# A change to a kernel

A Trainium2 kernel in raw Bass. Each change is traced through the code before it is run; then its result is given, and at the end why.

## The inputs

From the reference program:

~~~python
kernel_name = 'mk_gnn_ffn_d1_gnn_r8_49a7ac'
~~~

The reference program's inputs, by name, type and shape:

~~~text
x: float32 [6250, 256]
src: int32 [200000]
dst: int32 [200000]
L0_gnn_W1: float32 [256, 256]
L0_gnn_a_src1: float32 [4, 64]
L0_gnn_a_dst1: float32 [4, 64]
L0_gnn_b1: float32 [256]
L0_gnn_W2: float32 [256, 256]
L0_gnn_a_src2: float32 [4, 64]
L0_gnn_a_dst2: float32 [4, 64]
L0_gnn_b2: float32 [256]
L0_ffn_Wr: float32 [256, 8]
L0_ffn_br: float32 [8]
L0_ffn_ln_g: float32 [8, 256]
L0_ffn_ln_b: float32 [8, 256]
L0_ffn_W1: float32 [8, 256, 1024]
L0_ffn_b1: float32 [8, 1024]
L0_ffn_W2: float32 [8, 1024, 256]
L0_ffn_b2: float32 [8, 256]
~~~

## The kernel

This version passes the check below. Parts that the changes do not touch are left out, as marked.

~~~python
from contextlib import ExitStack
import concourse.bass as bass
from concourse import mybir
F32 = mybir.dt.float32
BF16 = mybir.dt.bfloat16
F16 = mybir.dt.float16
I32 = mybir.dt.int32
ALU = mybir.AluOpType
ACT = mybir.ActivationFunctionType
AX = mybir.AxisListType
P = 128
N_NODES = 6250
D = 256
HEADS = 4
C = D // HEADS
ROW = D + HEADS
N_EDGES = 200000
EXPERTS = 8
HID = 1024
EPS = 1e-5
SLOPE = 0.2
NB = -(-N_NODES // P)
TAIL = N_NODES - (NB - 1) * P
NPAD = NB * P
DIRS = 2
EP = 125
ECOLS = N_EDGES // EP
CHUNKS = 4
CC = ECOLS // CHUNKS
GC = 5
NG = CC // GC
ITEMS = -(-(EP * CC + NB * (P - 1)) // P)
ITEMS += -ITEMS % 8
N_ITEMS = DIRS * CHUNKS * ITEMS
PACK = 4
ACC_BITS = 7
# ... lines 37 to 40 left out
class Count:
    def __init__(self, sem, eng):
        self.sem, self.eng, self.n = sem, eng, 0
    def mark(self, ins):
        ins.then_inc(self.sem, 1)
        self.n = self.n + 1
    def link(self, ins):
        self.mark(ins)
        self.eng.wait_ge(self.sem, self.n)
def after(eng, sem, value):
    if not isinstance(value, int) or value > 0:
        eng.wait_ge(sem, value)
class Scope(ExitStack):
    def __init__(self, nc, stage):
        super().__init__()
        self.nc, self.stage = nc, stage
    def sb(self, name, shape, dt):
        return self.enter_context(self.nc.sbuf_tensor(f"{self.stage}_{name}", shape, dt))
    def ps(self, name, shape, dt=F32):
        return self.enter_context(self.nc.psum_tensor(f"{self.stage}_{name}", shape, dt))
    def sem(self, name):
        return self.enter_context(self.nc.semaphore(f"{self.stage}_{name}"))
# ... lines 63 to 81 left out
        def _(pool):
            nc.gpsimd.iota(row_i[:], [[1, 512]], base=0, channel_multiplier=0).then_inc(iota_done, 1)
            nc.gpsimd.iota(col_i[:], [[0, 1]], base=0, channel_multiplier=1).then_inc(iota_done, 1)
# ... lines 85 to 98 left out
def sort_edges(nc, s, k, edges):
# ... lines 100 to 102 left out
    BLOCKS = CC // (2 * GC)
    RING = 4
    with Scope(nc, "sort") as t:
# ... lines 106 to 145 left out
        acc_pair = t.sb("acc_pair", [1, ITEMS // PACK, PACK // 2], I32)
        small = t.ps("small", [P, 512])
        bucket_tot = small[0:NB, 64:64 + P]
        group_base, bucket_end = small[0:NG, 256:256 + NB], small[0:NB, 448:450]
        rank = [t.ps(f"rank{i}", [EP, 2 * GC, NB]) for i in range(2)]
        got_a = t.ps("got_a", [P, ITEMS])
        got_b = t.ps("got_b", [P, ITEMS])
        bucket_row = t.ps("bucket_row", [P, ITEMS])
        column_tot = bucket_row[0:NG, 0:GC * NB].rearrange("p (c b) -> p c b", c=GC)
        tgt_landed, src_landed = t.sem("tgt_landed"), t.sem("src_landed")
# ... lines 156 to 165 left out
        with nc.Block() as block:
            @block.sync
            def _(sp):
                for n in range(DIRS * CHUNKS):
                    r, q = divmod(n, CHUNKS)
                    by = [edges[x, :].rearrange("(p c) -> p c", p=EP) for x in (1 - r, r)]
                    if n:
                        sp.wait_ge(ids_used, n)
                    sp.dma_start(tgt[:], by[0][:, q * CC:(q + 1) * CC]).then_inc(tgt_landed, 16)
                    sp.dma_start(src[:], by[1][:, q * CC:(q + 1) * CC]).then_inc(src_landed, 16)
            @block.vector
            def _(dve):
# ... lines 178 to 232 left out
                    def pair(i):
                        for u in range(2):
                            dve.wait_ge(rank_made, i * 2 + (n * BLOCKS + u + 1))
                            v.tensor_tensor(chosen[:, u], rank[u][:],
                                            in_bucket[:, bass.ds(i * (4 * GC) + u * 2 * GC, 2 * GC), :],
                                            ALU.mult).then_inc(rank_read, 1)
                        dve.wait_ge(rank_read, i * 2 + (n * BLOCKS + 2))
                        v.tensor_reduce(slot[:, bass.ds(i * (4 * GC), 4 * GC)],
                                        chosen[:].rearrange("p u c b -> p (u c) b"), AX.X,
                                        ALU.add).then_inc(slots_picked, 1)
# ... lines 243 to 252 left out
                def put_column(c, at, wait):
                    if wait is not None:
                        dve.wait_ge(puts_used, wait)
                    part, item = part_f[:, bass.ds(c, 1)], item_f[:, bass.ds(c, 1)]
                    v.tensor_scalar(put_a[:, at], k.row16[0:EP, 0:P], part, load_a[:, bass.ds(c, 1)],
                                    ALU.is_equal, ALU.mult)
                    v.tensor_scalar(put_b[:, at], k.row16[0:EP, 0:P], part, load_b[:, bass.ds(c, 1)],
                                    ALU.is_equal, ALU.mult)
                    v.tensor_scalar(put_item[:, at], k.row16[0:EP, 0:ITEMS], item, None,
                                    ALU.is_equal).then_inc(puts_made, 1)
                def put_columns(n):
                    for u in range(RING):
                        put_column(u, u, n * CC - RING + u + 1 if n else None)
                    with dve.Fori(1, CC // RING) as i:
                        for u in range(RING):
                            put_column(i * RING + u, u, i * RING + (n * CC - RING + u + 1))
                def unpack_items(n):
                    at = slice(n * ITEMS, (n + 1) * ITEMS)
                    dve.wait_ge(puts_used, (n + 1) * CC)
                    steps.link(v.tensor_copy(moved_i[:], got_a[:]))
                    v.tensor_scalar(moved_lo[:], moved_i[:], 255, None, ALU.bitwise_and)
                    steps.link(v.tensor_scalar(moved_hi[:], moved_i[:], 8, None, ALU.arith_shift_right))
                    v.tensor_scalar(k.target[:, at], moved_lo[:], -1.0, None, ALU.add)
                    steps.link(v.scalar_tensor_tensor(out=src_f[:], in0=moved_hi[:], scalar=1024.0,
                                                      in1=got_b[:], op0=ALU.mult, op1=ALU.add))
                    v.tensor_scalar(k.src_row[:, at], src_f[:], float(n // CHUNKS * NPAD), None, ALU.add)
                for n in range(DIRS * CHUNKS):
# ... lines 280 to 283 left out
                    unpack_items(n)
            @block.tensor
            def _(pe):
                mm = nc.tensor.matmul
                def count_groups(n):
                    def group(g, first, last):
                        return mm(column_tot, window[:, bass.ds(g * -1 + (NG - 1), NG)],
                                  in_bucket[:, bass.ds(g * GC, GC), :], start=first, stop=last)
                    pe.wait_ge(hot_made, n + 1)
                    group(0, True, False)
                    with pe.Fori(1, NG - 1) as g:
                        group(g, False, False)
                    group(NG - 1, False, True).then_inc(totals_made, 1)
                def bases(n):
                    pe.wait_ge(totals_read, n + 1)
                    mm(bucket_tot, totals[:], k.ones[0:NG, :], start=True, stop=True).then_inc(fill_made, 1)
                    pe.wait_ge(items_made, n + 1)
                    mm(group_base, k.below[0:NG, 0:NG], totals[:], start=True, stop=False)
                    mm(group_base, items[:, 0:NG], k.below_items[0:NB, 0:NB], start=False, stop=True)
                    mm(bucket_end, k.upto[0:NB, 0:NB], items[:, 0:2], start=True,
                       stop=True).then_inc(base_made, 1)
                    pe.wait_ge(ends_read, n + 1)
                    mm(bucket_row[0:1, :], k.ones_bf[0:NB, 0:1], past_end[:], start=True,
                       stop=True).then_inc(buckets_made, 1)
                    pe.wait_ge(diag_made, n + 1)
# ... lines 309 to 323 left out
                def ranks(n):
                    for u in range(2):
                        rank_block(0, u)
                    with pe.Fori(1, BLOCKS // 2) as i:
                        for u in range(2):
                            pe.wait_ge(rank_read, i * 2 + (n * BLOCKS + u - 1))
                            rank_block(i, u)
                def move(c, at, n, first=False, last=False):
                    pe.wait_ge(puts_made, c + (n * CC + 1))
                    mm(got_a[:], put_a[:, at], put_item[:, at], start=first, stop=last)
                    mm(got_b[:], put_b[:, at], put_item[:, at], start=first, stop=last).then_inc(puts_used, 1)
# ... lines 335 to 345 left out
def leaky(v, out, x):
    return v.scalar_tensor_tensor(out=out, in0=x, scalar=SLOPE, in1=x, op0=ALU.mult, op1=ALU.max)
def moments(nc, steps, stats, mean, tmp):
    v = nc.vector
    v.tensor_tensor(mean, stats[:, :, 1], stats[:, :, 4], ALU.add)
    steps.link(v.tensor_tensor(tmp, stats[:, :, 1], stats[:, :, 4], ALU.subtract))
    v.tensor_scalar(mean, mean, 0.5, None, ALU.mult)
    steps.link(v.scalar_tensor_tensor(out=tmp, in0=tmp, scalar=D / 4, in1=tmp, op0=ALU.mult, op1=ALU.mult))
    steps.link(v.tensor_tensor(tmp, tmp, stats[:, :, 2], ALU.add))
    steps.link(v.tensor_tensor(tmp, tmp, stats[:, :, 5], ALU.add))
    return v.tensor_scalar(tmp, tmp, 1.0 / D, EPS, ALU.mult, ALU.add)
def node_tables(nc, s, k, x, weights, table):
    k.acc = s.sb("acc", [P, DIRS * NB, ROW], F32)
    k.pieces = s.sb("pieces", [P, DIRS * NB, 2 * HEADS, 3], BF16)
    WIDE = ROW + HEADS
    with Scope(nc, "nodes") as t:
# ... lines 362 to 364 left out
        prod = t.sb("prod", [P, D], F32)
        stats = t.sb("stats", [P, NB, 6], F32)
        mean = t.sb("mean", [P, NB], F32)
        tmp = t.sb("tmp", [P, NB], F32)
        std = t.sb("std", [P, NB], F32)
        rstd = t.sb("rstd", [P, NB], F32)
        xn = t.sb("xn", [P, 2, D], F32)
        xt = t.sb("xt", [P, 2, 2, P], F32)
        logit_t = t.sb("logit_t", [P, DIRS * NB, HEADS], F32)
        tops = t.sb("tops", [P, DIRS, HEADS], F32)
        bound0 = t.sb("bound0", [P, DIRS, HEADS], F32)
        z = t.sb("z", [P, DIRS * NB, HEADS], F32)
        bound = t.sb("bound", [P, DIRS * NB, HEADS], F32)
        turned = [t.ps(f"turned{i}", [P, 2, P]) for i in range(2)]
        hs = [[t.ps(f"hs{i}{r}", [P, WIDE]) for r in range(DIRS)] for i in range(2)]
        XG = 7
        x_landed = [t.sem(f"x_landed{i}") for i in range(NB // XG + 1)]
        w_landed, a_landed = t.sem("w_landed"), t.sem("a_landed")
        node_steps = t.sem("node_steps")
        stats_made = t.sem("stats_made")
        var_made, std_made = t.sem("var_made"), t.sem("std_made")
        normed, turned_made, turned_read = t.sem("normed"), t.sem("turned_made"), t.sem("turned_read")
        h_made, h0_read, h1_read = t.sem("h_made"), t.sem("h0_read"), t.sem("h1_read")
        w_made, table_written = t.sem("w_made"), t.sem("table_written")
        tops_made, bound_made = t.sem("tops_made"), t.sem("bound_made")
        z_made, p_made, acc_started = t.sem("z_made"), t.sem("p_made"), t.sem("acc_started")
        pad_cleared = t.sem("pad_cleared")
        FULL = NB - 1
        with nc.Block() as block:
            @block.sync
            def _(sp):
                for r in range(DIRS):
                    sp.dma_start(w[:, r, :, 0:D], weights[r][0].rearrange("(k p) n -> p k n", p=P)).then_inc(w_landed, 16)
                    for y in range(2):
                        row = weights[r][1 + y].rearrange("(o h) c -> o (h c)", o=1)
                        sp.dma_start(a[:, r, y, :], row.to_broadcast([P, D])).then_inc(a_landed, 16)
                for i in range(NB // XG + 1):
                    if i * XG < FULL:
                        end = min((i + 1) * XG, FULL)
                        sp.dma_start(xs[:, i * XG:end, :], x[i * XG * P:end * P, :].rearrange(
                            "(b p) n -> p b n", p=P)).then_inc(x_landed[i], 16)
                sp.wait_ge(pad_cleared, 1)
                sp.dma_start(xs[0:TAIL, FULL, :], x[FULL * P:N_NODES, :]).then_inc(x_landed[NB // XG], 16)
                for r in range(DIRS):
                    sp.wait_ge((h0_read, h1_read)[r], NB)
                    sp.dma_start(table[r * NPAD:(r + 1) * NPAD, :].rearrange("(b p) n -> p b n", p=P),
                                 k.acc[:, r * NB:(r + 1) * NB, :]).then_inc(table_written, 16)
                sp.wait_ge(table_written, 16 * DIRS)
            @block.gpsimd
            def _(pool):
                pool.wait_ge(tops_made, 1)
                nc.gpsimd.partition_all_reduce(bound0[:].rearrange("p r h -> p (r h)"),
                                               tops[:].rearrange("p r h -> p (r h)"), P,
                                               bass.bass_isa.ReduceOp.max).then_inc(bound_made, 1)
            @block.vector
            def _(dve):
                v = nc.vector
                steps = Count(node_steps, dve)
                v.memset(xs[:, FULL, :], 0.0).then_inc(pad_cleared, 1)
                dve.wait_ge(w_landed, 16 * DIRS)
                dve.wait_ge(a_landed, 16 * 2 * DIRS)
                for r in range(DIRS):
                    for kt in range(2):
                        for y in range(2):
                            steps.link(v.tensor_tensor(prod[:], w[:, r, kt, 0:D], a[:, r, y, :], ALU.mult))
                            v.tensor_reduce(w[:, r, kt, D + y * HEADS:D + (y + 1) * HEADS],
                                            prod[:].rearrange("p (h c) -> p h c", h=HEADS),
                                            AX.X, ALU.add).then_inc(w_made, 1)
                            dve.wait_ge(w_made, (r * 2 + kt) * 2 + y + 1)
                for i in range(NB // XG + 1):
                    dve.wait_ge(x_landed[i], 16)
                with dve.Fori(0, NB) as i:
                    v.bn_stats(stats[:, bass.ds(i, 1), :].rearrange("p o n -> p (o n)"),
                               xs[:, bass.ds(i, 1), :].rearrange("p o n -> p (o n)")).then_inc(stats_made, 1)
                dve.wait_ge(stats_made, NB)
                moments(nc, steps, stats, mean[:], tmp[:]).then_inc(var_made, 1)
                dve.wait_ge(std_made, 1)
                steps.link(v.reciprocal(rstd[:], std[:]))
                def normalise(m, u):
                    after(dve, turned_made, m - 1)
                    v.tensor_scalar(xn[:, u], xs[:, bass.ds(m, 1), :].rearrange("p o n -> p (o n)"),
                                    mean[:, bass.ds(m, 1)], rstd[:, bass.ds(m, 1)],
                                    ALU.subtract, ALU.mult).then_inc(normed, 1)
                def keep_h0(m, u):
                    dve.wait_ge(h_made, m + 1)
                    v.tensor_copy(logit_t[:, bass.ds(m, 1), :].rearrange("p o h -> p (o h)"),
                                  hs[u][0][:, ROW:WIDE])
                    v.tensor_copy(k.acc[:, bass.ds(m, 1), :].rearrange("p o n -> p (o n)"),
                                  hs[u][0][:, 0:ROW]).then_inc(h0_read, 1)
                normalise(0, 0)
                normalise(1, 1)
                keep_h0(0, 0)
                with dve.Fori(1, FULL // 2) as i:
                    for u in range(2):
                        normalise(i * 2 + u, u)
                        keep_h0(i * 2 + (u - 1), (u + 1) % 2)
                normalise(FULL, 0)
                keep_h0(FULL - 1, 1)
                keep_h0(FULL, 0)
                dve.wait_ge(h0_read, NB)
                dve.wait_ge(h1_read, NB)
                for r in range(DIRS):
                    last = v.tensor_reduce(tops[:, r, :], k.acc[:, r * NB:r * NB + FULL, D:ROW].rearrange(
                        "p b h -> p h b"), AX.X, ALU.max)
                steps.link(last)
                for r in range(DIRS):
                    last = v.tensor_tensor(tops[0:TAIL, r, :], tops[0:TAIL, r, :],
                                           k.acc[0:TAIL, r * NB + FULL, D:ROW], ALU.max)
                last.then_inc(tops_made, 1)
                dve.wait_ge(bound_made, 1)
                for r in range(DIRS):
                    at = slice(r * NB, (r + 1) * NB)
                    last = v.tensor_tensor(bound[:, at, :], logit_t[:, at, :],
                                           bound0[:, r:r + 1, :].to_broadcast([P, NB, HEADS]), ALU.add)
                steps.link(v.tensor_tensor(z[:], logit_t[:], k.acc[:, :, D:ROW], ALU.add))
                leaky(v, bound[:], bound[:])
                steps.link(leaky(v, z[:], z[:]))
                v.tensor_tensor(z[:], z[:], bound[:], ALU.subtract).then_inc(z_made, 1)
                for y, of in enumerate((logit_t, bound)):
                    for piece in range(3):
                        part = k.pieces[:, :, y * HEADS:(y + 1) * HEADS, piece]
                        steps.link(v.tensor_copy(part, of[:]))
                        if piece < 2:
                            steps.link(v.tensor_tensor(of[:], of[:], part, ALU.subtract))
                dve.wait_ge(p_made, 1)
                dve.wait_ge(table_written, 16 * DIRS)
                for r in range(DIRS):
                    at = slice(r * NB, (r + 1) * NB)
                    h = k.acc[:, at, 0:D].rearrange("p b (h c) -> p b h c", h=HEADS)
                    v.tensor_tensor(h, h, z[:, at, :].unsqueeze(3).to_broadcast([P, NB, HEADS, C]), ALU.mult)
                v.tensor_copy(k.acc[:, :, D:ROW], z[:])
            @block.scalar
            def _(act):
                act.wait_ge(var_made, 1)
                nc.scalar.activation(std[:], tmp[:], ACT.Sqrt).then_inc(std_made, 1)
                def keep_h1(m, u):
                    act.wait_ge(h_made, m + 1)
                    nc.scalar.copy(logit_t[:, bass.ds(m + NB, 1), :].rearrange("p o h -> p (o h)"),
                                   hs[u][1][:, ROW:WIDE])
                    nc.scalar.copy(k.acc[:, bass.ds(m + NB, 1), :].rearrange("p o n -> p (o n)"),
                                   hs[u][1][:, 0:ROW]).then_inc(h1_read, 1)
                def keep_turned(m, u):
                    act.wait_ge(turned_made, m + 1)
                    after(act, h_made, m - 1)
                    nc.scalar.copy(xt[:, u], turned[u][:]).then_inc(turned_read, 1)
                keep_turned(0, 0)
                keep_turned(1, 1)
                keep_h1(0, 0)
                with act.Fori(1, FULL // 2) as i:
                    for u in range(2):
                        keep_turned(i * 2 + u, u)
                        keep_h1(i * 2 + (u - 1), (u + 1) % 2)
                keep_turned(FULL, 0)
                keep_h1(FULL - 1, 1)
                keep_h1(FULL, 0)
                act.wait_ge(z_made, 1)
                nc.scalar.activation(z[:], z[:], ACT.Exp).then_inc(p_made, 1)
            @block.tensor
            def _(pe):
                def turn(m, u):
                    pe.wait_ge(normed, m + 1)
                    after(pe, turned_read, m - 1)
                    for kt in range(2):
                        last = nc.tensor.transpose(turned[u][:, kt, :], xn[:, u, kt * P:(kt + 1) * P],
                                                   k.ident[:])
                    last.then_inc(turned_made, 1)
                def product(m, u):
                    pe.wait_ge(turned_read, m + 1)
                    after(pe, h0_read, m - 1)
                    after(pe, h1_read, m - 1)
                    for r in range(DIRS):
                        for kt in range(2):
                            last = nc.tensor.matmul(hs[u][r][:], xt[:, u, kt, :], w[:, r, kt, :],
                                                    start=kt == 0, stop=kt == 1)
                    last.then_inc(h_made, 1)
                pe.wait_ge(w_made, DIRS * 4)
                turn(0, 0)
                turn(1, 1)
                product(0, 0)
                with pe.Fori(1, FULL // 2) as i:
                    for u in range(2):
                        turn(i * 2 + u, u)
                        product(i * 2 + (u - 1), (u + 1) % 2)
                turn(FULL, 0)
                product(FULL - 1, 1)
                product(FULL, 0)
def edge_sums(nc, s, k, table):
    J = PACK
    R = 8
    STEPS = N_ITEMS // J
    assert N_ITEMS % (J * R) == 0
    with Scope(nc, "edges") as t:
        rows = t.sb("rows", [P, R, J, ROW], F32)
        idx = t.sb("idx", [P, R, J], I32)
        hot = t.sb("hot", [P, R, J, P], F32)
        hot_t = t.sb("hot_t", [P, 2, J, P], BF16)
        logit = t.sb("logit", [P, 2, J, 2 * HEADS], F32)
        z = t.sb("z_edge", [P, 2, J, HEADS], F32)
        lz = t.sb("lz", [P, 2, J, HEADS], F32)
        turned = [t.ps(f"turned_hot{i}", [P, J, P]) for i in range(2)]
        found = t.ps("found", [P, J, 2 * HEADS, 3])
        sums = [t.ps(f"sums{j}", [P, ROW]) for j in range(J)]
        idx_made, pool_gate = t.sem("idx_made"), t.sem("pool_gate")
        gathered = [t.sem(f"gathered{i}") for i in range(R)]
        hot_made, turned_made, turned_read = t.sem("hot_made"), t.sem("hot_turned"), t.sem("hot_kept")
        found_made, found_read = t.sem("found_made"), t.sem("found_read")
        z_made, p_made, weighed = t.sem("z_made"), t.sem("p_made"), t.sem("weighed")
        summed, added = t.sem("summed"), t.sem("added")
        edge_steps = t.sem("edge_steps")
        LINKS = 2
        with nc.Block() as block:
            def loop(eng, step):
                for n in range(R):
                    step(n, n, 0)
                with eng.Fori(1, STEPS // R - 1) as i:
                    for u in range(R):
                        step(i * R + u, u, i)
                for n in range(STEPS - R, STEPS):
                    step(n, n % R, n // R)
            def comes(n):
                return not isinstance(n, int) or n < STEPS
            def item_accs(eng, n):
                return eng.value_load(k.item_acc[0:1, bass.ds(n, 1)], min_val=0,
                                      max_val=(1 << PACK * ACC_BITS) - 1)
            def item_acc(accs, j):
                return nc.s_assert_within(
                    accs >> j * ACC_BITS & (1 << ACC_BITS) - 1, 0, DIRS * NB - 1,
                    skip_runtime_bounds_check_because="sort_edges keeps every number below DIRS * NB")
            @block.gpsimd
            def _(pool):
                def step(n, u, i):
                    pool.wait_ge(idx_made, n + 1)
                    after(pool, summed, (n - (R - 1)) * J)
                    pool.sem_inc(pool_gate, 1)
                    for j in range(J):
                        nc.gpsimd.indirect_dma_start(
                            out=rows[:, u, j, :], out_offset=None, in_=table,
                            in_offset=bass.IndirectOffsetOnAxis(ap=idx[:, u, j:j + 1], axis=0),
                        ).then_inc(gathered[u], 16)
                loop(pool, step)
            @block.scalar
            def _(act):
                def copy_idx(n, u):
                    nc.scalar.copy(idx[:, u, :], k.src_row[:, bass.ds(n * J, J)]).then_inc(idx_made, 1)
                def keep_turned(n, u):
                    act.wait_ge(turned_made, n + 1)
                    after(act, found_made, n - 1)
                    nc.scalar.copy(hot_t[:, u % 2], turned[u % 2][:]).then_inc(turned_read, 1)
                def weights(n, u):
                    act.wait_ge(z_made, n + 1)
                    nc.scalar.activation(rows[:, u % R, :, D:ROW], z[:, u % 2], ACT.Exp).then_inc(p_made, 1)
                def step(n, u, i):
                    if comes(n + 3):
                        keep_turned(n + 3, u + 3)
                    if comes(n + 2):
                        weights(n + 2, u + 2)
                    if comes(n + R):
                        copy_idx(n + R, u)
                for n in range(R):
                    copy_idx(n, n)
                for n in range(3):
                    keep_turned(n, n)
                for n in range(2):
                    weights(n, n)
                loop(act, step)
            @block.tensor
            def _(pe):
                def turn(n, u):
                    pe.wait_ge(hot_made, n + 1)
                    after(pe, turned_read, n - 1)
                    for j in range(J):
                        last = nc.tensor.transpose(turned[u % 2][:, j, :], hot[:, u % R, j, :], k.ident[:])
                    last.then_inc(turned_made, 1)
                def look_up(n, u):
                    pe.wait_ge(turned_read, n + 1)
                    after(pe, found_read, n)
                    accs = item_accs(pe, n)
                    for j in range(J):
                        acc = item_acc(accs, j)
                        last = nc.tensor.matmul(found[:, j].rearrange("p v t -> p (v t)"), hot_t[:, u % 2, j, :],
                                                k.pieces[:, bass.ds(acc, 1), :, :].rearrange(
                                                    "p o v t -> p (o v t)"), start=True, stop=True)
                    last.then_inc(found_made, 1)
                def step(n, u, i):
                    if comes(n + 3):
                        turn(n + 3, u + 3)
                    if comes(n + 2):
                        look_up(n + 2, u + 2)
                    pe.wait_ge(weighed, n + 1)
                    for j in range(J):
                        after(pe, added, n * J + (j + 1 - J))
                        nc.tensor.matmul(sums[j][:], hot[:, u % R, j, :], rows[:, u, j, :], start=True,
                                         stop=True).then_inc(summed, 1)
                turn(0, 0)
                turn(1, 1)
                look_up(0, 0)
                turn(2, 2)
                look_up(1, 1)
                loop(pe, step)
            @block.vector
            def _(dve):
                v = nc.vector
                def make_hot(n, u):
                    v.tensor_tensor(hot[:, u % R], k.row_bf[:].unsqueeze(1).to_broadcast([P, J, P]),
                                    k.target[:, bass.ds(n * J, J)].unsqueeze(2).to_broadcast([P, J, P]),
                                    ALU.is_equal).then_inc(hot_made, 1)
                def link(ins, n, at):
                    ins.then_inc(edge_steps, 1)
                    dve.wait_ge(edge_steps, n * LINKS + at + 1)
                def add_sums(n):
                    accs = item_accs(dve, n)
                    for j in range(J):
                        acc = item_acc(accs, j)
                        a = k.acc[:, bass.ds(acc, 1), :].rearrange("p o n -> p (o n)")
                        dve.wait_ge(summed, n * J + (j + 1))
                        after(dve, added, n * J + j)
                        v.tensor_tensor(a, a, sums[j][:], ALU.add).then_inc(added, 1)
                def logits(n, u, i):
                    lg = logit[:, u % 2]
                    dve.wait_ge(found_made, n + 1)
                    v.tensor_reduce(lg.rearrange("p j v -> p (j v)"), found[:].rearrange(
                        "p j v t -> p (j v) t"), AX.X, ALU.add).then_inc(found_read, 1)
                    dve.wait_ge(found_read, n + 1)
                    dve.wait_ge(gathered[u % R], i * (16 * J) + 16 * J * (1 + u // R))
                    link(v.tensor_tensor(z[:, u % 2], rows[:, u % R, :, D:ROW], lg[:, :, 0:HEADS], ALU.add), n, 0)
                    link(leaky(v, lz[:, u % 2], z[:, u % 2]), n, 1)
                    v.tensor_tensor(z[:, u % 2], lz[:, u % 2], lg[:, :, HEADS:], ALU.subtract).then_inc(z_made, 1)
                def weigh(n, u):
                    dve.wait_ge(p_made, n + 1)
                    h = rows[:, u % R, :, 0:D].rearrange("p j (h c) -> p j h c", h=HEADS)
                    weight = rows[:, u % R, :, D:ROW].unsqueeze(3).to_broadcast([P, J, HEADS, C])
                    v.tensor_tensor(h, h, weight, ALU.mult).then_inc(weighed, 1)
                def step(n, u, i):
                    if comes(n + 1):
                        weigh(n + 1, u + 1)
                    add_sums(n)
                    if comes(n + 2):
                        logits(n + 2, u + 2, i)
                    if comes(n + 4):
                        make_hot(n + 4, u + 4)
                for n in range(4):
                    make_hot(n, n)
                for n in range(2):
                    logits(n, n, 0)
                weigh(0, 0)
                loop(dve, step)
def combine(nc, s, k, x, gnn_bias, router_w, router_b, bias2):
    k.route = s.sb("route", [P, NB, EXPERTS], F32)
    FULL = NB - 1
    with Scope(nc, "mix") as t:
        u_all = t.sb("u_all", [P, NB, D], F32)
        bias = t.sb("bias", [P, DIRS, D], F32)
        wr = t.sb("wr", [P, 2, EXPERTS], F32)
        br = t.sb("br", [P, EXPERTS], F32)
        b2 = t.sb("b2", [EXPERTS, D], F32)
        stats = t.sb("stats", [P, 2, NB, 6], F32)
        mean = t.sb("mean", [P, 2, NB], F32)
        tmp = t.sb("tmp", [P, 2, NB], F32)
        std = t.sb("std", [P, 2, NB], F32)
        rstd = t.sb("rstd", [P, 2, NB], F32)
        inv = k.acc[:, :, D:ROW]
        xn = t.sb("xn2", [P, 2, D], F32)
        un = t.sb("un", [P, 2, D], F32)
        routed = t.sb("routed", [P, 2, EXPERTS], F32)
        ut = t.sb("ut", [P, 2, 2, P], F32)
        lg = t.sb("lg", [P, NB, EXPERTS], F32)
        lower = k.route
        first = t.sb("first", [P, NB, EXPERTS], F32)
        second = t.sb("second", [P, NB, EXPERTS], F32)
        top = t.sb("top", [P, NB], F32)
        top2 = t.sb("top2", [P, NB], F32)
        at1 = t.sb("at1", [P, NB], F32)
        wt = t.sb("wt", [EXPERTS, 2, P], F32)
        turned = [t.ps(f"turned_u{i}", [P, 2, P]) for i in range(2)]
        turned_n = [t.ps(f"turned_n{i}", [P, 2, P]) for i in range(2)]
        scores = [t.ps(f"scores{i}", [P, EXPERTS]) for i in range(2)]
        plus = [t.ps(f"plus{i}", [P, D]) for i in range(2)]
        x_landed, small_landed = t.sem("x2_landed"), t.sem("small_landed")
        tail_landed = t.sem("tail_landed")
        pad_cleared = t.sem("pad_cleared2")
        mix = t.sem("mix_steps")
        stats_made, var_made, std_made = t.sem("stats2_made"), t.sem("var2_made"), t.sem("std2_made")
        normed, turned_made, turned_read = t.sem("normed2"), t.sem("turned2_made"), t.sem("turned2_read")
        kept, scored, scores_read = t.sem("kept"), t.sem("scored"), t.sem("scores_read")
        diff_made, exp_made, route_made = t.sem("diff_made"), t.sem("exp_made"), t.sem("route_made")
        routed_made = t.sem("routed_made")
        wt_made, wt_read, plus_made, plus_read = t.sem("wt_made"), t.sem("wt_read"), t.sem("plus_made"), t.sem("plus_read")
        def over_tiles(eng, step):
            for n in range(2):
                step(n, n)
            with eng.Fori(1, FULL // 2) as i:
                for u in range(2):
                    step(i * 2 + u, u)
            step(FULL, 0)
        def tile(a, n):
            return a[:, bass.ds(n, 1), 0:D].rearrange("p o n -> p (o n)")
        with nc.Block() as block:
            @block.sync
            def _(sp):
                sp.dma_start(u_all[:, 0:FULL, :], x[0:FULL * P, :].rearrange(
                    "(b p) n -> p b n", p=P)).then_inc(x_landed, 16)
                sp.wait_ge(pad_cleared, 1)
                sp.dma_start(u_all[0:TAIL, FULL, :], x[FULL * P:N_NODES, :]).then_inc(tail_landed, 16)
                for r in range(DIRS):
                    sp.dma_start(bias[:, r, :], gnn_bias[r].rearrange("(o n) -> o n", o=1).to_broadcast(
                        [P, D])).then_inc(small_landed, 16)
                sp.dma_start(wr[:], router_w.rearrange("(k p) e -> p k e", p=P)).then_inc(small_landed, 16)
                sp.dma_start(br[:], router_b.rearrange("(o n) -> o n", o=1).to_broadcast(
                    [P, EXPERTS])).then_inc(small_landed, 16)
                sp.dma_start(b2[:], bias2).then_inc(small_landed, 16)
            @block.vector
            def _(dve):
                v = nc.vector
                steps = Count(mix, dve)
                v.memset(u_all[:, FULL, :], 0.0).then_inc(pad_cleared, 1)
                steps.link(v.reciprocal(inv, inv))
                steps.link(v.tensor_scalar(inv, inv, 0.5, None, ALU.mult))
                for r in range(DIRS):
                    at = slice(r * NB, (r + 1) * NB)
                    h = k.acc[:, at, 0:D].rearrange("p b (h c) -> p b h c", h=HEADS)
                    steps.link(v.tensor_tensor(h, h, inv[:, at, :].unsqueeze(3).to_broadcast([P, NB, HEADS, C]),
                                               ALU.mult))
                x2 = k.acc[:, 0:NB, 0:D]
                steps.link(v.tensor_tensor(x2, x2, k.acc[:, NB:, 0:D], ALU.add))
                dve.wait_ge(small_landed, 16 * (DIRS + 3))
                steps.link(v.tensor_tensor(bias[:, 0, :], bias[:, 0, :], bias[:, 1, :], ALU.add))
                steps.link(v.tensor_scalar(bias[:, 0, :], bias[:, 0, :], 0.5, None, ALU.mult))
                steps.link(v.tensor_tensor(x2, x2, bias[:, 0:1, :].to_broadcast([P, NB, D]), ALU.add))
                dve.wait_ge(x_landed, 16)
                dve.wait_ge(tail_landed, 16)
                steps.link(v.tensor_tensor(x2, x2, u_all[:], ALU.add))
                with dve.Fori(0, NB) as i:
                    v.bn_stats(stats[:, 0, bass.ds(i, 1), :].rearrange("p o n -> p (o n)"),
                               tile(k.acc, i)).then_inc(stats_made, 1)
                dve.wait_ge(stats_made, NB)
                moments(nc, steps, stats[:, 0], mean[:, 0], tmp[:, 0]).then_inc(var_made, 1)
                dve.wait_ge(std_made, 1)
                steps.link(v.reciprocal(rstd[:, 0], std[:, 0]))
                with dve.Fori(0, NB) as i:
                    v.tensor_scalar(tile(u_all, i), tile(k.acc, i), mean[:, 0, bass.ds(i, 1)],
                                    rstd[:, 0, bass.ds(i, 1)], ALU.subtract, ALU.mult).then_inc(stats_made, 1)
                dve.wait_ge(stats_made, 2 * NB)
                with dve.Fori(0, NB) as i:
                    v.bn_stats(stats[:, 1, bass.ds(i, 1), :].rearrange("p o n -> p (o n)"),
                               tile(u_all, i)).then_inc(stats_made, 1)
                dve.wait_ge(stats_made, 3 * NB)
                moments(nc, steps, stats[:, 1], mean[:, 1], tmp[:, 1]).then_inc(var_made, 1)
                dve.wait_ge(std_made, 2)
                steps.link(v.reciprocal(rstd[:, 1], std[:, 1]))
                def step(n, u):
                    after(dve, turned_made, n - 1)
                    v.tensor_copy(un[:, u], tile(u_all, n))
                    v.tensor_scalar(xn[:, u], tile(u_all, n), mean[:, 1, bass.ds(n, 1)],
                                    rstd[:, 1, bass.ds(n, 1)], ALU.subtract, ALU.mult).then_inc(normed, 1)
                    dve.wait_ge(scored, n + 1)
                    v.tensor_tensor(lg[:, bass.ds(n, 1), :].rearrange("p o n -> p (o n)"), scores[u][:], br[:],
                                    ALU.add).then_inc(scores_read, 1)
                over_tiles(dve, step)
                dve.wait_ge(scores_read, NB)
                wide = [P, NB, EXPERTS]
                number = k.rowf[:, 0:EXPERTS].unsqueeze(1).to_broadcast(wide)
                def pick(of, best, out):
                    steps.link(v.tensor_reduce(best[:], of[:], AX.X, ALU.max))
                    steps.link(v.tensor_tensor(out[:], of[:], best[:].unsqueeze(2).to_broadcast(wide), ALU.is_lt))
                    steps.link(v.scalar_tensor_tensor(out=out[:], in0=out[:], scalar=float(P), in1=number,
                                                      op0=ALU.mult, op1=ALU.add))
                    steps.link(v.tensor_reduce(at1[:], out[:], AX.X, ALU.min))
                    steps.link(v.tensor_tensor(out[:], at1[:].unsqueeze(2).to_broadcast(wide), number,
                                               ALU.is_equal))
                pick(lg, top, first)
                steps.link(v.scalar_tensor_tensor(out=lower[:], in0=first[:], scalar=-1e30, in1=lg[:],
                                                  op0=ALU.mult, op1=ALU.add))
                pick(lower, top2, second)
                v.tensor_tensor(lg[:], lg[:], top[:].unsqueeze(2).to_broadcast(wide),
                                ALU.subtract).then_inc(diff_made, 1)
                steps.link(v.tensor_tensor(first[:], first[:], second[:], ALU.add))
                dve.wait_ge(exp_made, 1)
                steps.link(v.tensor_tensor(first[:], first[:], lg[:], ALU.mult))
                steps.link(v.tensor_reduce(top[:], first[:], AX.X, ALU.add))
                steps.link(v.reciprocal(top2[:], top[:]))
                v.tensor_tensor(k.route[:], first[:], top2[:].unsqueeze(2).to_broadcast(wide),
                                ALU.mult).then_inc(route_made, 1)
                def add_bias(n, u):
                    dve.wait_ge(plus_made, n + 1)
                    v.tensor_tensor(tile(k.acc, n), tile(k.acc, n), plus[u][:], ALU.add).then_inc(plus_read, 1)
                over_tiles(dve, add_bias)
            @block.scalar
            def _(act):
                for y in range(2):
                    act.wait_ge(var_made, y + 1)
                    nc.scalar.activation(std[:, y], tmp[:, y], ACT.Sqrt).then_inc(std_made, 1)
                def step(n, u):
                    act.wait_ge(turned_made, n + 1)
                    after(act, scored, n - 1)
                    nc.scalar.copy(ut[:, u], turned[u][:]).then_inc(turned_read, 1)
                    nc.scalar.copy(tile(k.acc, n + NB), turned_n[u][:].rearrange("p k n -> p (k n)")).then_inc(kept, 1)
                over_tiles(act, step)
                act.wait_ge(diff_made, 1)
                nc.scalar.activation(lg[:], lg[:], ACT.Exp).then_inc(exp_made, 1)
                act.wait_ge(route_made, 1)
                def keep_wt(n, u):
                    after(act, wt_made, n - 1)
                    nc.scalar.copy(routed[:, u, :], k.route[:, bass.ds(n, 1), :].rearrange(
                        "p o e -> p (o e)")).then_inc(routed_made, 1)
                    act.wait_ge(wt_made, n + 1)
                    after(act, plus_made, n - 1)
                    nc.scalar.copy(wt[:, u, :], turned[u][0:EXPERTS, 0, :]).then_inc(wt_read, 1)
                over_tiles(act, keep_wt)
            @block.tensor
            def _(pe):
                pe.wait_ge(small_landed, 16 * (DIRS + 3))
                def step(n, u):
                    pe.wait_ge(normed, n + 1)
                    after(pe, kept, n - 1)
                    for kt in range(2):
                        nc.tensor.transpose(turned[u][:, kt, :], un[:, u, kt * P:(kt + 1) * P], k.ident[:])
                    for kt in range(2):
                        last = nc.tensor.transpose(turned_n[u][:, kt, :], xn[:, u, kt * P:(kt + 1) * P], k.ident[:])
                    last.then_inc(turned_made, 1)
                    pe.wait_ge(turned_read, n + 1)
                    after(pe, scores_read, n - 1)
                    for kt in range(2):
                        last = nc.tensor.matmul(scores[u][:], ut[:, u, kt, :], wr[:, kt, :], start=kt == 0,
                                                stop=kt == 1)
                    last.then_inc(scored, 1)
                over_tiles(pe, step)
                def bias_term(n, u):
                    pe.wait_ge(routed_made, n + 1)
                    after(pe, wt_read, n - 1)
                    nc.tensor.transpose(turned[u][0:EXPERTS, 0, :], routed[:, u, :], k.ident[:]).then_inc(wt_made, 1)
                    pe.wait_ge(wt_read, n + 1)
                    after(pe, plus_read, n - 1)
                    nc.tensor.matmul(plus[u][:], wt[:, u, :], b2[:], start=True, stop=True).then_inc(plus_made, 1)
                pe.wait_ge(kept, NB)
                over_tiles(pe, bias_term)
def experts(nc, s, k, ln_g, ln_b, w1, b1, w2, out):
    HB = HID // P
    GT = 4
    GROUPS = NB // GT
    PER = GROUPS + 1
    FULL = NB - 1
    NH = 4
    with Scope(nc, "ffn") as t:
        w1s = [t.sb(f"w1_{i}", [P, 2, HID], F32) for i in range(2)]
        w2s = [t.sb(f"w2_{i}", [P, HB, D], F32) for i in range(2)]
        hid = t.sb("hid", [P, HB, GT * P], F32)
        lg = t.sb("ln_g_sb", [P, EXPERTS, 2], F32)
        lb = t.sb("ln_b_sb", [P, EXPERTS, 2], F32)
        b1s = t.sb("b1_sb", [P, EXPERTS, HB], F32)
        bias = t.sb("hid_bias", [P, 2, HB], F32)
        hps = [t.ps(f"hps{i}", [P, GT * P]) for i in range(NH)]
        yps = [t.ps(f"yps{i}", [P, D]) for i in range(2)]
        bps = t.ps("bps", [P, HB])
        w1_landed = [t.sem(f"w1_landed{i}") for i in range(2)]
        w2_landed = [t.sem(f"w2_landed{i}") for i in range(2)]
# ... lines 920 to 925 left out
        with nc.Block() as block:
            def over_groups(eng, e, group):
                with eng.Fori(0, GROUPS) as g:
                    group(g * GT, GT, e * (PER * HB) + g * HB, e * NB + g * GT)
                group(FULL, 1, e * (PER * HB) + GROUPS * HB, e * NB + FULL)
            def over_experts(eng, expert):
                with eng.Fori(0, EXPERTS // 2) as i:
                    for u in range(2):
                        expert(i * 2 + u, u, i)
            @block.sync
            def _(sp):
                sp.dma_start(lg[:], ln_g).then_inc(small_landed, 16)
                sp.dma_start(lb[:], ln_b).then_inc(small_landed, 16)
                sp.dma_start(b1s[:], b1).then_inc(small_landed, 16)
                def load(e, u):
                    sp.dma_start(w1s[u][:], w1[bass.ds(e, 1), :, :].rearrange(
                        "o (k p) n -> p (o k) n", p=P)).then_inc(w1_landed[u], 16)
                    sp.dma_start(w2s[u][:], w2[bass.ds(e, 1), :, :].rearrange(
                        "o (k p) n -> p (o k) n", p=P)).then_inc(w2_landed[u], 16)
# ... lines 945 to 954 left out
                sp.wait_ge(out_written, 32)
            @block.tensor
            def _(pe):
                mm = nc.tensor.matmul
                pe.sem_inc(y_made1, 1)
                pe.wait_ge(small_landed, 48)
# ... lines 961 to 993 left out
                def expert(e, u, i):
                    act.wait_ge(bias_ready, e + 1)
                    def group(tile0, tiles, h0, t0):
                        for hb in range(HB):
                            act.wait_ge(h_made, h0 + (hb + 1))
                            if hb == 0:
                                act.wait_ge(y_made1, t0 + 1)
                            nc.scalar.activation(hid[:, hb, 0:tiles * P], hps[hb % NH][:, 0:tiles * P], ACT.Gelu,
                                                 bias=bias[:, u, hb:hb + 1]).then_inc(h_kept, 1)
                    over_groups(act, e, group)
                over_experts(act, expert)
            @block.vector
            def _(dve):
                v = nc.vector
                dve.sem_inc(y_added, 2)
                def expert(e, u, i):
# ... lines 1010 to 1012 left out
                    for kt in range(2):
                        last = v.tensor_scalar(w1s[u][:, kt, :], w1s[u][:, kt, :],
                                               lg[:, bass.ds(e, 1), kt:kt + 1].rearrange("p o k -> p (o k)"),
                                               None, ALU.mult)
                    last.then_inc(bias_ready, 1)
                    def group(tile0, tiles, h0, t0):
                        for b in range(tiles):
                            dve.wait_ge(y_made1, t0 + (b + 2))
                            x2 = k.acc[:, bass.ds(tile0 + b, 1), 0:D].rearrange("p o n -> p (o n)")
                            part = k.route[:, bass.ds(tile0 + b, 1), bass.ds(e, 1)].rearrange("p o e -> p (o e)")
                            v.scalar_tensor_tensor(out=x2, in0=yps[b % 2][:], scalar=part, in1=x2,
                                                   op0=ALU.mult, op1=ALU.add).then_inc(y_added, 1)
                    over_groups(dve, e, group)
                over_experts(dve, expert)
def build_program(nc, a, out):
    table = nc.dram_tensor("h_table", [DIRS * NPAD, ROW], F32, kind="Internal").ap()
# ... lines 1029 to 1039 left out
def kernel(**inputs):
# ... lines 1041 to 1049 left out
    for name, a in host.items():
        arrays[f"in_{name}"] = a
        aps[name] = nc.dram_tensor(f"in_{name}", a.shape, mybir.dt.from_np(a.dtype), kind="ExternalInput").ap()
    out = nc.dram_tensor("out", [N_NODES, D], F32, kind="ExternalOutput").ap()
# ... lines 1054 to 1057 left out
~~~

## The check

Each version is built for the chip and then run in the instruction-level simulator with its race detector on. The run must end, and the outputs must be finite and agree with the reference within bounds. A version can fail by a data race, a semaphore race, a deadlock, NaN or inf, wrong values, a read of memory that it has not written, or a refusal by the build. The simulator fills memory that was never written with NaN and refuses most reads of bytes that still belong to an earlier tile. The race detector takes semaphore waits and drains, with what follows from them, as order. Queue order serves between TensorE's matmuls and transposes, except in the row-tile case below; on another engine it does not order a compute instruction's write after an earlier compute instruction's read, whatever the distance. It also counts as data races, when nothing orders them, two engines on one PSUM bank and 32-partition quadrant, reads included; two matmuls from different row tiles of one tiling mode into one bank and quadrant; and two Pool instructions in which different Q7 cores both read or both write the same 16 partitions, the cores being counted from each operand's start partition. A wait on an engine's compute instruction covers its earlier compute instructions. Most reads of SBUF or PSUM bytes last written under another tensor's name are refused, padding included.

## Change 1, to the kernel above

~~~diff
--- before.py
+++ after.py
@@ -562,7 +562,7 @@
         z = t.sb("z_edge", [P, 2, J, HEADS], F32)
         lz = t.sb("lz", [P, 2, J, HEADS], F32)
         turned = [t.ps(f"turned_hot{i}", [P, J, P]) for i in range(2)]
-        found = t.ps("found", [P, J, 2 * HEADS, 3])
+        found = t.ps("found", [P, 2, J, 2 * HEADS, 3])
         sums = [t.ps(f"sums{j}", [P, ROW]) for j in range(J)]
         idx_made, pool_gate = t.sem("idx_made"), t.sem("pool_gate")
         gathered = [t.sem(f"gathered{i}") for i in range(R)]
@@ -637,11 +637,11 @@
                     last.then_inc(turned_made, 1)
                 def look_up(n, u):
                     pe.wait_ge(turned_read, n + 1)
-                    after(pe, found_read, n)
+                    after(pe, found_read, n - 1)
                     accs = item_accs(pe, n)
                     for j in range(J):
                         acc = item_acc(accs, j)
-                        last = nc.tensor.matmul(found[:, j].rearrange("p v t -> p (v t)"), hot_t[:, u % 2, j, :],
+                        last = nc.tensor.matmul(found[:, u % 2, j].rearrange("p v t -> p (v t)"), hot_t[:, u % 2, j, :],
                                                 k.pieces[:, bass.ds(acc, 1), :, :].rearrange(
                                                     "p o v t -> p (o v t)"), start=True, stop=True)
                     last.then_inc(found_made, 1)
@@ -682,7 +682,7 @@
                 def logits(n, u, i):
                     lg = logit[:, u % 2]
                     dve.wait_ge(found_made, n + 1)
-                    v.tensor_reduce(lg.rearrange("p j v -> p (j v)"), found[:].rearrange(
+                    v.tensor_reduce(lg.rearrange("p j v -> p (j v)"), found[:, u % 2].rearrange(
                         "p j v t -> p (j v) t"), AX.X, ALU.add).then_inc(found_read, 1)
                     dve.wait_ge(found_read, n + 1)
                     dve.wait_ge(gathered[u % R], i * (16 * J) + 16 * J * (1 + u // R))
@@ -700,9 +700,9 @@
                     add_sums(n)
                     if comes(n + 2):
                         logits(n + 2, u + 2, i)
-                    if comes(n + 4):
-                        make_hot(n + 4, u + 4)
-                for n in range(4):
+                    if comes(n + 5):
+                        make_hot(n + 5, u + 5)
+                for n in range(5):
                     make_hot(n, n)
                 for n in range(2):
                     logits(n, n, 0)
~~~

### Trace

1. The diff, hunk by hunk, all in `edge_sums`.
- Hunk 1: the PSUM tensor `found` grows from `[P, J, 2 * HEADS, 3]` to `[P, 2, J, 2 * HEADS, 3]`.
- Hunk 2: in `look_up` on TensorE, the wait on `found_read` drops from `n` to `n - 1`, and the matmul output becomes `found[:, u % 2, j]`.
- Hunk 3: in `logits` on VectorE, the `tensor_reduce` reads `found[:, u % 2]`; `found_made` and `found_read` are untouched.
- Hunk 4: `make_hot` runs five steps ahead instead of four, and the prologue makes five tiles; this touches the ring `hot` (R = 8 slots), `hot_made` and `k.target`.

2. Size and banks of `found`. J = 4 and 2 * HEADS = 8, so one slot holds 4 × 8 × 3 = 96 fp32 = 384 bytes per partition. Two slots are 768 bytes, declared as one tensor, well below the 2048 bytes of a bank. Slot 0 is bytes 0 to 383 and slot 1 bytes 384 to 767, contiguous.
The other PSUM tensors of the scope: each `turned_hot` is 4 × 128 × 4 = 2048 bytes, two banks in all; each of the four `sums` is 260 × 4 = 1040 bytes. With one bank per tensor that is 2 + 1 + 4 = 7 of 8 banks, before and after. `found` follows two tensors of exactly one bank each, so it starts on a bank boundary, and both slots lie in that one bank. Space does not refuse the build.

3. Operands. Each matmul writes `found[:, u % 2, j]`, 24 contiguous fp32 at byte 384·(u % 2) + 96·j, a static fp32-aligned address inside one bank. The reduce reads `found[:, u % 2]` of shape [P, J, 8, 3], regrouped as `p (j v) t`; j and v stay adjacent with steps 24 and 3, so the merge is valid. It has one PSUM input. Slot parity: `look_up(n + 2, u + 2)` and `logits(n + 2, u + 2, i)` both use u % 2, and with R = 8 even, u % 2 equals n % 2 on both engines. Writer and reader name the same slot, and `logits(n)` waits `found_made >= n + 1` before the first read of either slot.

4. Written-bits. Every `look_up` matmul has `start=True, stop=True`. The Trainium skill, page PSUM — Partial Sum Buffer, states that such a matmul clears the bits of the whole bank but leaves data outside its output in place. Nothing accumulates in `found`, so writing slot 1 does not spoil the values in slot 0.

5. Byte-level reuse of a slot. `look_up(n)` overwrites slot n % 2, last read by `logits(n - 2)`. That reduce raises `found_read` to n − 1, and the new wait is `found_read >= n - 1`. For n = 2 the wait is 1, met by the reduce of `logits(0)`; for n = 9 it is 8, met by `logits(7)`. By address the reuse is ordered.

6. Bank-level overlap. Question: can TensorE write slot n % 2 while VectorE reads slot (n − 1) % 2 of the same bank? The prologue on TensorE is `turn(0, 0)`, `turn(1, 1)`, `look_up(0, 0)`, `turn(2, 2)`, `look_up(1, 1)`.
- `look_up(0)` writes bytes 0 to 383 and raises `found_made` to 1.
- VectorE, after `make_hot` 0 to 4, enters `logits(0)`, waits `found_made >= 1` and reads bytes 0 to 383 on all 128 partitions.
- `turn(2)` waits `hot_made >= 3` and `turned_read >= 1`. `hot_made` = 3 comes from a `make_hot` issued before `logits(0)`, so it says nothing of the reduce.
- `look_up(1)` waits `turned_read >= 2`. ScalarE's `keep_turned(1)` waits `turned_made >= 2` and `after(act, found_made, 0)`, which is skipped. No VectorE read lies on that chain.
- `after(pe, found_read, n - 1)` with n = 1 has the value 0, and `after` emits no wait for `value > 0` false. The old line waited `found_read >= 1` here.
So the four matmuls of `look_up(1)` into bytes 384 to 767 have no order with the reduce of `logits(0)`. In the other direction, that reduce waits only for `found_made >= 1`, not 2. The outputs cover 128 partitions, all four quadrants. The same PSUM page states that two engines on one bank and quadrant collide even at disjoint columns, and the check counts that as a data race. This pair is unordered on every schedule.

7. The same pair in the loop. At step n = 0 TensorE runs `turn(3)`, then `look_up(2)` with `found_read >= 1`. `turn(3)` waits `hot_made >= 4`, again from the VectorE prologue ahead of both `logits`. So `look_up(2)` is unordered with the reduce of `logits(1)`. In a middle trip, `look_up(n + 2)` follows `pe.wait_ge(weighed, n)` of step n − 1, which covers `weigh(n - 1)`, issued in VectorE step n − 2 before `logits(n)`. It also follows the wait on `added` up to `add_sums(n - 2)`, also before `logits(n)`. `turn(n + 3)` waits on `make_hot(n + 3)`, now issued in step n − 2, after `logits(n)` and before `logits(n + 1)`. The read of `logits(n + 1)` stays uncovered, so the conflict repeats each trip up to the last look-up.

8. The `hot` ring. In step n, `make_hot(n + 5)` writes slot (n + 5) % 8, last holding tile n − 3. That tile was read by `turn(n - 3)` and by the `sums` matmuls of step n − 3. Just before it, `add_sums(n)` executes `dve.wait_ge(summed, n * J + (j + 1))`, which covers the matmuls of step n and all earlier TensorE work. For n = 3, slot 0 is rewritten after `summed >= 16`, past step 0's four matmuls. This line closes the reuse. The prologue fills slots 0 to 4, each a first write.

9. Counts and ends. `hot_made` still rises once per tile in order, so `hot_made >= n + 1` still means tile n. `comes` is always true for a register n. The hardware loop ends at n = STEPS − 9, where n + 5 = STEPS − 4 is in range, and the static tail stops `make_hot` at STEPS − 1. `k.target` is read within its bounds. `make_hot` has no wait of its own and the other changed wait is looser, so no cycle is added. `turn(n + 3)` gets its tile one step earlier than before.

10. Weighing. Space, operands, parity, written-bits and the `hot` ring all close, and the values would be right by address. The one fault is the pair in steps 6 and 7: both slots of `found` share a bank, and the loosened `found_read` wait no longer keeps TensorE's write apart from VectorE's read. It is met first in the prologue, between `look_up(1)` and `logits(0)`. The forecast is a data race reported as a PSUM bank conflict on `found`.

Verdict before the run: it fails with a data race (chance of passing: 5 in 100).

### Result

The version failed with a data race.

~~~text
PsumBankConflict: PSUM bank conflict (core 0): PE WRITE(edges_found) and the earlier DVE READ(edges_found) both use PSUM bank 2, partitions 0-31, and nothing orders them: the earlier instruction is DVE instruction #10648 and engine PE is only synchronized with DVE instructions through #10645.
Prior Instruction I-7129 : DVE TensorReduce wait:S[edges_found_made]>=1 out=[dt.float32@edges_logit_set:[[64, 128], [1, 32]]] in=[dt.float32@edges_found_set:[[192, 128], [3, 32], [1, 3]]] op=AluOpType.add axis=AxisListType.X  update:S[edges_found_read]++1
Current Instruction I-5468 :  PE Matmult out=[dt.float32@edges_found_set+96:[[192, 128], [1, 24]]] in=[dt.bfloat16@all_pieces_set:R[PE_tmp_5466][[2352, 128], [1, 24]], dt.bfloat16@edges_hot_t_set+512:[[1024, 128], [1, 128]]] start_tensor_calc=True stop_tensor_calc=True tile_size=(128, 128) tile_position=(0, 0) 
~~~

## Trying a fix

Trace step 6 found this fault. The DVE TensorReduce waiting `edges_found_made` >= 1 is `logits(0)`; the PE Matmult at `edges_found_set+96`, the second slot, is `look_up(1)`. Both use bank 2. A separate tensor per slot keeps the looser wait and takes the eighth bank.

~~~diff
--- before.py
+++ after.py
@@ -563,5 +563,5 @@
         lz = t.sb("lz", [P, 2, J, HEADS], F32)
         turned = [t.ps(f"turned_hot{i}", [P, J, P]) for i in range(2)]
-        found = t.ps("found", [P, 2, J, 2 * HEADS, 3])
+        found = [t.ps(f"found{i}", [P, J, 2 * HEADS, 3]) for i in range(2)]
         sums = [t.ps(f"sums{j}", [P, ROW]) for j in range(J)]
         idx_made, pool_gate = t.sem("idx_made"), t.sem("pool_gate")
@@ -642,5 +642,5 @@
                     for j in range(J):
                         acc = item_acc(accs, j)
-                        last = nc.tensor.matmul(found[:, u % 2, j].rearrange("p v t -> p (v t)"), hot_t[:, u % 2, j, :],
+                        last = nc.tensor.matmul(found[u % 2][:, j].rearrange("p v t -> p (v t)"), hot_t[:, u % 2, j, :],
                                                 k.pieces[:, bass.ds(acc, 1), :, :].rearrange(
                                                     "p o v t -> p (o v t)"), start=True, stop=True)
@@ -683,5 +683,5 @@
                     lg = logit[:, u % 2]
                     dve.wait_ge(found_made, n + 1)
-                    v.tensor_reduce(lg.rearrange("p j v -> p (j v)"), found[:, u % 2].rearrange(
+                    v.tensor_reduce(lg.rearrange("p j v -> p (j v)"), found[u % 2][:].rearrange(
                         "p j v t -> p (j v) t"), AX.X, ALU.add).then_inc(found_read, 1)
                     dve.wait_ge(found_read, n + 1)
~~~

With one bank per slot, `look_up(n + 1)` and the reduce of `logits(n)` never share a bank, and `found_read >= n - 1` orders the reuse of one slot. The scope then holds 2 + 2 + 4 = 8 PSUM tensors, exactly 8 banks if each is padded to one, as the eight tensors of `combine` suggest. An outer PSUM tensor among the left-out lines would break that total. The `hot` ring closes through `summed`, so a pass is likely. Chance of passing: 93 in 100.

The patched version passed the check.

The pass confirms that one tensor per slot removes the conflict, and shows that the PSUM allocation fits; the patched version was not run on a chip. The patch cures the fault: the `n - 1` wait now orders each slot's reuse in its own bank. It keeps the whole change and gives up the spare bank. Restoring `after(pe, found_read, n)` would also mend it, at the cost of the overlap. The forecast's outer-tensor remark rested on left-out lines.

## Why change 1 failed

The deciding rule comes from the Trainium skill, page PSUM — Partial Sum Buffer: two engines may not use one bank and quadrant at once, even at disjoint columns. That page records error 1004 and mostly wrong data for the colliding reader, so a run on a chip would be spoiled whenever the two overlap. Before the change, `after(pe, found_read, n)` kept TensorE off that bank until the previous reduce had finished.

The trace in hindsight. The verdict before the run was right, and step 6 decided it. Step 2 rested on a guess about placement, "it starts on a bank boundary", since the allocator is not printed; the message confirms bank 2 and partitions 0-31 for both accesses, with nothing to order them, which is all that the conflict needs. Step 7's repeat of the conflict in the loop is not shown by the message, which stops at the prologue pair. The patched version keeps `make_hot(n + 5, u + 5)` and the `n - 1` wait, and its pass agrees with steps 5, 8 and 9. The trace named no second fault, and none showed.

To carry over. When a change double-buffers a PSUM tensor by adding a slot dimension and loosens the wait between TensorE's write and another engine's read, add up the bytes and check that the slots fall in different banks or, inside one bank, in different 32-partition quadrants. Slots that share a 2 KiB bank and a quadrant still need an order between the write of one and the read of the other, as the full wait gave here.
